# Transformer decoder stack: self and cross attention, sign-weight layer, quantised feed-forward network

A Trainium2 kernel in raw Bass, and a series of changes to it. Each change is traced through the code, then its result is given.

The kernel streams weight and context chunks through a ring of four float32 slots. ScalarE and VectorE split most chunks into a high and a low bfloat16 part, and TensorE multiplies them in three passes. In cross attention, a loop over four batches builds keys and values, and GpSimd copies that batch's queries from `qx` into `qb`. For each of four heads and four row groups, TensorE writes scores to banks 0 to 4, transposes the exponentials through banks 5 and 6, accumulates the output in bank 7 and transposes it into `out_block(u)`, from which `out_hi` and `out_lo` write it back to `qx`. Counting semaphores with thresholds built from the loop indices (`sx_done`, `ex_done`, `px_lo`, `ot_lo` and others) order the engines.

## The inputs

The reference program's inputs, by name, type and shape:

~~~text
x: float32 [4, 64, 1024]
ctx_4096: float32 [4, 1024, 1024]
L0_xattn_x1_scale: float32 [1]
L0_xattn_x1_zp: float32 [1]
L0_xattn_x2_scale: float32 [1]
L0_xattn_x2_zp: float32 [1]
L0_attn_w_qkv: float32 [1536, 1024]
L0_attn_w_o: float32 [1024, 1024]
L0_ffn_weight: float32 [1024, 1024]
L0_ffn_bias: float32 [1024]
L0_ffn_gate_w: float32 [8, 1024]
L0_ffn_in_channel_scale: float32 [8, 1024]
L0_ffn_out_channel_scale: float32 [8, 1024]
L1_xattn_Wq: float32 [1024, 4096]
L1_xattn_Wk: float32 [1024, 512]
L1_xattn_Wv: float32 [1024, 512]
L1_xattn_Wo: float32 [4096, 1024]
L1_attn_w_qkv: float32 [6144, 1024]
L1_attn_w_dense: float32 [1024, 4096]
L1_ffn_gate_qweight: int32 [128, 2752]
L1_ffn_gate_scales: float32 [8, 2752]
L1_ffn_gate_qzeros: int32 [8, 344]
L1_ffn_gate_g_idx: int32 [1024]
L1_ffn_up_qweight: int32 [128, 2752]
L1_ffn_up_scales: float32 [8, 2752]
L1_ffn_up_qzeros: int32 [8, 344]
L1_ffn_up_g_idx: int32 [1024]
L1_ffn_down_qweight: int32 [344, 1024]
L1_ffn_down_scales: float32 [21, 1024]
L1_ffn_down_qzeros: int32 [21, 128]
L1_ffn_down_g_idx: int32 [2752]
~~~

## The kernel

This version passes the check below. Parts that the changes do not touch are left out, as marked.

~~~python
from contextlib import ExitStack
import numpy as np
import concourse.bass as bass
from concourse import mybir
F32 = mybir.dt.float32
BF16 = mybir.dt.bfloat16
I32 = mybir.dt.int32
ALU = mybir.AluOpType
ACT = mybir.ActivationFunctionType
AX = mybir.AxisListType.X
ds = bass.ds
P = 128
B, S, D = 4, 64, 1024
TT = B * S // P
T = B * S
KT = D // P
C = 1024
CH = 2048
NF, NB = 4, 2
EPS = 1e-5
MAGIC = float(3 << 22)
ZC = 128.0
H0, KV0, HD0 = 32, 8, 32
HX, KVX, HDX = 32, 4, 128
GX = HX // KVX
NKX = C + S
KTX = NKX // P + 1
H1, KV1, HD1 = 32, 8, 128
INTER, PACK = 2752, 8
RI = INTER // PACK
RB = [(0, 128), (128, 128), (256, RI - 256)]
GROUPS = 8, INTER // 128
STREAM = [("ctx", 16), ("q0", 4), ("kv0", 2), ("wo0", 4), ("sign", 4), ("kvx", 4), ("qx", 16),
# ... lines 34 to 38 left out
CHUNKS = _n
RESIDENT = FIRST["kvx"], FIRST["kvx"] + 4
def used_before(g):
    return g - min(max(g - RESIDENT[0], 0), 4)
def split_before(g):
    return g - min(max(g - FIRST["sign"], 0), 4)
class Chain:
    def __init__(self, eng, sem):
        self.eng, self.sem, self.n = eng, sem, 0
    def __call__(self, ins):
        ins.then_inc(self.sem, 1)
        self.n += 1
        self.wait()
    def wait(self):
        self.eng.wait_ge(self.sem, self.n)
    def mark(self, ins):
        ins.then_inc(self.sem, 1)
        self.n += 1
def build(nc, stream_d, small_d, ident_d, mask_d, rope_d, blockmask_d, group_of_row_d, x_d, gate0_d, scales0_d,
          bias_d, qw_d, qd_d, sgu_d, sd_d, z_d, ggu_d, gd_d, out_d):
    with ExitStack() as ctx:
        def sb(name, shape, dt):
            return ctx.enter_context(nc.sbuf_tensor(name, shape, dt))
        def sem(name):
            return ctx.enter_context(nc.semaphore(name))
# ... lines 64 to 74 left out
        ps = ctx.enter_context(nc.psum_tensor("ps", [P, 8, 512], F32))
        class Carve:
            def __init__(self, at=0, region=arena):
                self.at, self.region = at // 2, region
            def __call__(self, n, dt=BF16):
                size = n if dt == BF16 else 2 * n
                a = self.region[:, self.at:self.at + size]
                self.at += size
                assert self.at <= self.region.shape[1], self.at * 2
                return a if dt == BF16 else a.bitcast(dt)
# ... lines 85 to 89 left out
        def column(n):
            a = st[:, cols[0]:cols[0] + n]
            cols[0] += n
            assert cols[0] <= 256
            return a
        def bank(i, n=1):
            return ps[:, i:i + n, :].rearrange("p b c -> p (b c)")
# ... lines 97 to 107 left out
        V, A, M, G = nc.vector, nc.scalar, nc.tensor, nc.gpsimd
        dchain, achain, gchain = Chain(V, dve_step), Chain(A, act_step), Chain(G, pool_step)
        def lin(i, step, c):
            return i * step + c
        def landed(eng, g, i=0):
            eng.wait_ge(w_in[g % NF], lin(i, 16, 16 * (g // NF + 1)))
        def split_hi(g, i=0, dst=None):
            landed(A, g, i)
            if dst is None:
                u = used_before(g - 1) if g > RESIDENT[1] or g < RESIDENT[0] else used_before(RESIDENT[0])
                A.wait_ge(w_used, lin(i, 4, u))
                dst = wh[:, g % NB, :]
            A.copy(dst, wf[:, g % NF, :]).then_inc(w_hi, 1)
        def split_lo(g, i=0, hi=None, lo=None):
            hi = wh[:, g % NB, :] if hi is None else hi
            lo = wl[:, g % NB, :] if lo is None else lo
            V.wait_ge(w_hi, lin(i, 4, split_before(g) + 1))
            V.tensor_tensor(lo, wf[:, g % NF, :], hi, ALU.subtract).then_inc(w_lo, 1)
        def sign_chunk(g):
            landed(V, g)
            V.wait_ge(w_used, used_before(g - 1))
            dchain(V.tensor_scalar(wl[:, g % NB, :], wf[:, g % NF, :], 0.0, None, ALU.is_lt))
            V.scalar_tensor_tensor(out=wh[:, g % NB, :], in0=wf[:, g % NF, :], scalar=0.0,
                                   in1=wl[:, g % NB, :], op0=ALU.is_gt, op1=ALU.subtract).then_inc(w_lo, 1)
        PAIRS = ((0, 0), (0, 1), (1, 0))
        def ring(w, g, kts):
            return (wh, wl)[w][:, g % NB, :].rearrange("p (k n) -> p k n", k=kts)
        def natural_chunk(g, lhs, kts, k0, base, width, first, last, i=0, passes=PAIRS):
            M.wait_ge(w_lo, lin(i, 4, g + 1))
            halves = width // 512
            for k in range(kts):
                for t in range(TT):
                    for pi, (a, w) in enumerate(passes):
                        for h in range(halves):
                            ins = M.matmul(bank(base + t * halves + h), lhs(a, k0 + k, t),
                                           ring(w, g, kts)[:, k, h * 512:(h + 1) * 512],
                                           start=(first and k == 0 and pi == 0),
                                           stop=(last and k == kts - 1 and pi == len(passes) - 1),
                                           skip_group_check=True)
            ins.then_inc(w_used, 1)
            return ins
        def open_banks(banks):
            for b in banks:
                M.matmul(bank(b), zeros[:], xTh[:, 0:4, 0:P], start=True, stop=False, skip_group_check=True)
        def xT(a, k, t):
            return (xTh, xTl)[a][:, k, t * P:(t + 1) * P]
        def add_to_x(base, following, n):
            V.wait_ge(w_used, used_before(FIRST[following] if following else CHUNKS))
            V.tensor_tensor(x[:].rearrange("p t c -> p (t c)"), bank(base, 4),
                            x[:].rearrange("p t c -> p (t c)"), ALU.add).then_inc(x_new, 1)
            V.wait_ge(x_new, n - 1)
# ... lines 159 to 162 left out
        def turns_before(k):
            return k + (1 if k > 2 else 0)
# ... lines 165 to 179 left out
        def ln_scalar(k):
            A.wait_ge(ln_var, TT * (k + 1))
            A.activation(std, mean_var[:, :, 1], ACT.Sqrt, bias=epsc).then_inc(ln_std, 1)
# ... lines 183 to 195 left out
        def turn_blocks(t, h):
            return slice(4 * h, 4 * h + 4), slice(t * P, (t + 1) * P)
        def turn_scalar(n):
            for q in range(4):
                ks, cs = turn_blocks(q // 2, q % 2)
                A.wait_ge(tr_done, 4 * n + q + 1)
                A.copy(xTh[:, ks, cs], bank(6 + q % 2).rearrange("p (k c) -> p k c", k=4)).then_inc(tr_hi, 1)
        def turn_vector(n):
            for q in range(4):
                ks, cs = turn_blocks(q // 2, q % 2)
                V.wait_ge(tr_hi, 4 * n + q + 1)
                V.tensor_tensor(xTl[:, ks, cs], bank(6 + q % 2).rearrange("p (k c) -> p k c", k=4),
                                xTh[:, ks, cs], ALU.subtract).then_inc(tr_lo, 1)
        def ready_ln(k):
            return lambda t: M.wait_ge(ln_rows, TT * k + t + 1)
# ... lines 211 to 214 left out
        def rows64(a):
            return a.rearrange("p (h c) -> p h c", c=S)
# ... lines 217 to 228 left out
        def softmax_scalar(prob, n):
            A.wait_ge(sm_in, n + 1)
            A.activation(prob, prob, ACT.Exp).then_inc(sm_exp, 1)
# ... lines 232 to 280 left out
        SCX = float(HDX) ** -0.5
        (q_hi, q_lo, kv_done, kv_hi, kv_lo, sx_done, mx_step, den_step, nmax_ready, ex_done, px_done, px_hi, px_lo, pv_done,
         o_ready, ot_done, ot_hi, ot_lo) = (sem(n) for n in (
             "q_hi", "q_lo", "kv_done", "kv_hi", "kv_lo", "sx_done", "mx_step", "den_step", "nmax_ready", "ex_done", "px_done",
             "px_hi", "px_lo", "pv_done", "o_ready", "ot_done", "ot_hi", "ot_lo"))
        def out_block(u):
            return bank(5 + (3 * (u + 1)) % 2 if u < 3 else 6)[:, 384:512]
        c4 = Carve()
        qk1 = [c4((H1 + KV1) * T).rearrange("p (t h c) -> p t h c", t=TT, h=H1 + KV1) for _ in range(2)]
        def of_batch(a, b, h, n):
            return qk1[a][:, b // 2, h:h + n, :].rearrange("p h (c e) -> p e (h c)", e=2)[:, b % 2, :]
# ... lines 292 to 316 left out
        SB = 688
# ... lines 318 to 320 left out
        NJ = RI
# ... lines 322 to 347 left out
                            rb = (6, 11, 15).index(q)
                            after(3 * jj + rb, rb, jj, i)
            two(0, False)
            with eng.Fori(1, 3) as i:
                two(i, False)
            two(3, True)
        def peeled(eng, n, body):
            body(0)
            with eng.Fori(1, n) as i:
                body(i)
        block = ctx.enter_context(nc.Block())
        @block.sync
        def _(sp):
            sp.dma_start(x[:], x_d).then_inc(x_in, 16)
            for dst, src in ((par, small_d), (ident[:], ident_d), (mask[:], mask_d), (gor, group_of_row_d)):
                sp.dma_start(dst, src).then_inc(const_in, 16)
            def load(g, i=0):
                sp.dma_start(wf[:, g % NF, :], stream_d[ds(lin(i, NF, g), 1)].rearrange("a p n -> (a p) n")
                             ).then_inc(w_in[g % NF], 16)
            for g in range(NF):
                load(g)
            for dst, src in ((rope.rearrange("p a c -> p (a c)"), rope_d), (blockmask, blockmask_d), (bias, bias_d),
                             (scales0[0:8], scales0_d), (gate_f, gate0_d)):
                sp.dma_start(dst, src).then_inc(small_in, 16)
            loops = (CHUNKS - NF) // NF
            def turns(first, times):
                with sp.Fori(0, times) as i:
                    for k in range(NF):
                        sp.wait_ge(w_lo, i * NF + first + k - NF + 1)
                        load(first + k, i)
            before, after = (FIRST["qx"] + 8 - NF) // NF, (FIRST["wox"] + 8) // NF
            turns(NF, before)
            sp.wait_ge(ln_rows, 8)
            sp.dma_start(out_d, x[:]).then_inc(x_saved, 16)
            turns(NF + NF * before, after - before)
            sp.wait_ge(sx_done, B * 16)
            sp.dma_start(x[:], out_d).then_inc(x_back, 16)
            turns(NF + NF * after, (CHUNKS - NF) // NF - after)
            for g in range(CHUNKS - CHUNKS % NF, CHUNKS):
                sp.wait_ge(w_lo, g - NF + 1)
                load(g)
            sp.wait_ge(w_used, used_before(CHUNKS))
            sp.dma_start(qd[:, 0:2, :], qd_d[0:256].rearrange("(r p) n -> p r n", p=P)).then_inc(qd_in, 16)
            sp.dma_start(qd[0:RI - 256, 2, :], qd_d[256:RI]).then_inc(qd_in, 16)
            sp.wait_ge(x_new, 5)
            sp.dma_start(out_d, x[:]).then_inc(out_done, 16)
            sp.wait_ge(out_done, 16)
        @block.gpsimd
        def _(_g):
            G.memset(xTh[:, :, T:T + S], 0.0).then_inc(pads_set, 1)
            G.memset(xTl[:, :, T:T + S], 0.0).then_inc(pads_set, 1)
            G.memset(work[:, :, NKX:KTX * P], 0.0).then_inc(pads_set, 1)
            G.memset(zeros[:], 0.0).then_inc(pads_set, 1)
            G.memset(epsc, EPS).then_inc(pads_set, 1)
            G.wait_ge(x_saved, 16)
            G.wait_ge(q_lo, 16)
            with G.Fori(0, B) as b:
                G.wait_ge(sx_done, b * 16)
                for a in range(2):
                    G.tensor_copy(qb[a].rearrange("p (h c) -> p h c", h=HX), qx[a][:, :, ds(b * S, S)]
                                  ).then_inc(qb_ready, 1)
            G.wait_ge(w_used, used_before(FIRST["qk1"]))
            G.wait_ge(const_in, 64)
            loads = [0]
            def fetch(dst, src):
                G.dma_start(dst, src).then_inc(prep_in, 16)
                loads[0] += 16
                G.wait_ge(prep_in, loads[0])
            gi = s_f[:, 0:512].bitcast(I32)
            gf = s_r[:, 0:512]
            for src, dst, dstz, blocks, groups in ((ggu_d[0], hot[:, 0], hotz[:, 0], 2, GROUPS[0]),
                                                   (ggu_d[1], hot[:, 1], hotz[:, 1], 2, GROUPS[0]),
                                                   (gd_d, hotd, hotdz, 6, GROUPS[1])):
                for q in range(blocks):
                    fetch(gi, src[q * 512:(q + 1) * 512].partition_broadcast(P))
                    gchain(G.tensor_copy(gf, gi))
                    gchain(G.tensor_scalar(s_f[:, 0:512], gf, 0.0, float(groups), ALU.is_lt, ALU.mult))
                    gchain(G.tensor_tensor(gf, gf, s_f[:, 0:512], ALU.add))
                    gchain(G.tensor_scalar(gf, gf, 0.0, float(groups - 1), ALU.max, ALU.min))
                    for d, c in ((dst, 0), (dstz, 1)):
                        ins = G.tensor_scalar(d[:, 4 * q:4 * q + 4, :], gf.rearrange("p (k r) -> p k r", k=4),
                                              gor[:, c:c + 1], None, ALU.is_equal)
                    gchain(ins)
            for src, dst, n, w in [(sgu_d[:, 0], sz[:, 0], INTER, SB), (sgu_d[:, 1], sz[:, 1], INTER, SB), (sd_d, szd, D, 512)]:
                for q in range(n // w):
                    c = slice(q * w, (q + 1) * w)
                    f, rest = s_f[:, 0:w], s_r[:, 0:w]
                    fetch(f[0:96], src[:, c])
                    gchain(G.tensor_copy(dst[0:96, c], f[0:96]))
                    gchain(G.tensor_tensor(rest[0:96], f[0:96], dst[0:96, c], ALU.subtract))
                    gchain(G.tensor_copy(dst[32:64, c], rest[32:64]))
                    gchain(G.tensor_copy(dst[64:96, c], rest[64:96]))
                    gchain(G.tensor_tensor(rest[64:96], rest[64:96], dst[64:96, c], ALU.subtract))
                    gchain(G.tensor_copy(dst[64:96, c], rest[64:96]))
            G.engine_nop().then_inc(parts_ready, 1)
            G.wait_ge(tr_lo, 24)
            G.dma_start(z_codes[96:128], z_d).then_inc(z_in, 16)
            G.wait_ge(av_lo1, 16)
            G.dma_start(qw, qw_d).then_inc(qw_in, 16)
            def low_w(n, s, kt, m, i=0):
                G.wait_ge(wh5, lin(i, 32, n + 1))
                G.tensor_tensor(Wl[:, s, m, kt, :], Wf[:, n % 2, :], Wh[:, s, m, kt, :], ALU.subtract).then_inc(wl5, 1)
            def low_h(n, rb, j, i=0):
                rows = RB[rb][1]
                G.wait_ge(h_hi, lin(i, 6, n + 1))
                G.tensor_tensor(hT[1][0:rows, ds(lin(i, 6, j * 3 + rb), 1), :].rearrange("p a c -> p (a c)"),
                                hrow[0:rows, n % 2, :],
                                hT[0][0:rows, ds(lin(i, 6, j * 3 + rb), 1), :].rearrange("p a c -> p (a c)"),
                                ALU.subtract).then_inc(h_lo, 1)
            ffn_schedule(low_w, low_h, G)
            for u in range(48):
                rows = RB[(u // 2) % 3][1]
                G.wait_ge(whd, u + 1)
                if u >= 3:
                    G.wait_ge(wd_taken, u - 2)
# ... lines 463 to 465 left out
        def _(_m):
# ... lines 467 to 539 left out
                                           pT0[w][:, pair, e * 64:e * 64 + 64], start=(pi == 0), stop=(pi == 2),
                                           skip_group_check=True)
                ins.then_inc(av_done0, 1)
            M.wait_ge(av_lo0, 4)
            for c in range(4):
                natural_chunk(FIRST["wo0"] + c, xT, 2, 2 * c, 4, D, c == 0, c == 3)
            turn_tensor(2, ready_ln(2))
            M.wait_ge(tr_lo, 12)
            M.wait_ge(gate_lo, 1)
            for t in range(TT):
                for k in range(KT):
                    for pi, (a, w) in enumerate(PAIRS):
                        ins = M.matmul(bank(4)[:, t * 8:(t + 1) * 8], xT(a, k, t), gate_w[w][:, k, :],
                                       start=(k == 0 and pi == 0), stop=(k == KT - 1 and pi == 2),
                                       skip_group_check=True)
            ins.then_inc(route_done, 1)
            M.wait_ge(route_ready, 1)
            for t in range(TT):
                ins = M.transpose(bank(5)[0:8, t * P:(t + 1) * P], route[:, t, :], ident[:])
            ins.then_inc(routeT_done, 1)
            M.wait_ge(routeT_ready, 1)
            for t in range(TT):
                for h in range(2):
                    ins = M.matmul(bank(2 * t + h), routeT[0:8, t, :], scales0[0:8, 0, h * 512:(h + 1) * 512],
                                   start=True, stop=True, skip_group_check=True)
            ins.then_inc(in_scale, 1)
            turn_tensor(3, lambda t: M.wait_ge(scaled, t + 1))
            for t in range(TT):
                if t:
                    M.wait_ge(out_scale_kept, 1)
                for h in range(2):
                    ins = M.matmul(bank(4 + h), routeT[0:8, t, :], scales0[0:8, 1, h * 512:(h + 1) * 512],
                                   start=True, stop=True, skip_group_check=True)
                ins.then_inc(out_scale, 1)
            M.wait_ge(tr_lo, 16)
            for c in range(4):
                natural_chunk(FIRST["sign"] + c, xT, 2, 2 * c, 0, D, c == 0, c == 3, passes=((0, 0), (1, 0)))
            turn_tensor(4, ready_ln(3))
            M.wait_ge(tr_lo, 20)
            def heads_chunk(c, g, i, lo_sem):
                M.wait_ge(w_lo, i * 4 + g + 1)
                if c >= 2 or not isinstance(i, int):
                    M.wait_ge(lo_sem, i * 4 + c - 1)
                for n2 in range(2):
                    for k in range(KT):
                        for pi, (a, w) in enumerate(PAIRS):
                            ins = M.matmul(bank(4 + c % 2)[:, n2 * T:(n2 + 1) * T],
                                           ring(w, g, KT)[:, k, n2 * P:(n2 + 1) * P], (xTh, xTl)[a][:, k, 0:T],
                                           start=(k == 0 and pi == 0), stop=(k == KT - 1 and pi == 2),
                                           skip_group_check=True)
                ins.then_inc(w_used, 1)
            def wq(i):
                for c in range(4):
                    heads_chunk(c, FIRST["qx"] + c, i, q_lo)
            peeled(M, 4, wq)
            M.wait_ge(q_lo, 16)
            with M.Fori(0, B) as b:
                M.wait_ge(ex_done, b * 16)
                for c in range(4):
                    g = FIRST["ctxT"] + c
                    M.wait_ge(w_lo, b * 4 + g + 1)
                    if c:
                        M.wait_ge(kv_lo, b * 10 + 2 * c - 1)
                    for h in range(KVX):
                        for k in range(KT):
                            for pi, (a, w) in enumerate(PAIRS):
                                ins = M.matmul(bank(0, 2)[:, h * 256:(h + 1) * 256],
                                               wkv[w][:, k, h * P:(h + 1) * P], ring(a, g, KT)[:, k, :],
                                               start=(k == 0 and pi == 0), stop=(k == KT - 1 and pi == 2),
                                               skip_group_check=True)
                    ins.then_inc(kv_done, 1)
                    if c:
                        M.wait_ge(kv_lo, b * 10 + 2 * c)
                    for kt in range(2):
                        for k in range(KT):
                            for pi, (a, w) in enumerate(PAIRS):
                                ins = M.matmul(bank(2 + kt), ring(a, g, KT)[:, k, kt * P:(kt + 1) * P],
                                               wkv[w][:, k, 512:1024], start=(k == 0 and pi == 0),
                                               stop=(k == KT - 1 and pi == 2), skip_group_check=True)
                    ins.then_inc(w_used, 1)
                for h in range(KVX):
                    for k in range(KT):
                        for pi, (a, w) in enumerate(PAIRS):
                            ins = M.matmul(bank(4)[:, h * S:(h + 1) * S], wkv[w][:, k, h * P:(h + 1) * P],
                                           (xTh, xTl)[a][:, k, ds(b * S, S)],
                                           start=(k == 0 and pi == 0), stop=(k == KT - 1 and pi == 2),
                                           skip_group_check=True)
                ins.then_inc(kv_done, 1)
                for k in range(KT):
                    for pi, (a, w) in enumerate(PAIRS):
                        ins = M.matmul(bank(5), (xTh, xTl)[a][:, k, ds(b * S, P)], wkv[w][:, k, 512:1024],
                                       start=(k == 0 and pi == 0), stop=(k == KT - 1 and pi == 2),
                                       skip_group_check=True)
                ins.then_inc(kv_done, 1)
                M.wait_ge(kv_lo, (b + 1) * 10)
                M.wait_ge(qb_ready, b * 2 + 2)
                def scores(h, u):
                    s = u % 2
                    for a0, n, out in ((0, 512, bank(2 * s)), (512, 512, bank(2 * s + 1)),
                                       (C, S, bank(4)[:, s * S:(s + 1) * S])):
                        for pi, (a, w) in enumerate(PAIRS):
                            ins = M.matmul(out, qb[a][:, ds(h * 8 * S + 2 * u * S, P)],
                                           kx[w][:, ds(h, 1), a0:a0 + n].rearrange("p a n -> p (a n)"),
                                           start=(pi == 0), stop=(pi == 2), skip_group_check=True)
                    ins.then_inc(sx_done, 1)
                def turn_out(h, u):
                    M.wait_ge(o_ready, b * 16 + h * 4 + u + 1)
                    M.transpose(out_block(u), orow[:, u % 2, :], ident[:]).then_inc(ot_done, 1)
                def four(h, last):
                    for u in range(4):
                        M.wait_ge(ex_done, b * 16 + h * 4 + u + 1)
                        for q in range(3):
                            if q == 2:
                                if not (last and u == 3):
                                    scores(h + (u + 1) // 4, (u + 1) % 4)
                                M.wait_ge(px_lo, b * 48 + h * 12 + 3 * u + 1)
                            if q == 1 and u == 0:
                                M.wait_ge(ot_lo, b * 16 + h * 4)
                            for kk in range(1 if q == 2 else 4):
                                kt = 4 * q + kk
                                ins = M.transpose(bank(5 + (3 * u + q) % 2)[:, kk * P:(kk + 1) * P],
                                                  work[:, u % 2, kt * P:(kt + 1) * P], ident[:])
                            ins.then_inc(px_done, 1)
                        if u:
                            turn_out(h, u - 1)
                        M.wait_ge(px_lo, b * 48 + h * 12 + 3 * u + 3)
                        M.wait_ge(ot_lo, b * 16 + h * 4 + u)
                        for kt in range(KTX):
                            for pi, (a, w) in enumerate(PAIRS):
                                ins = M.matmul(bank(7)[:, 0:P], pTx[a][:, kt, :],
                                               vx[w][:, kt, ds(h * P, P)], start=(kt == 0 and pi == 0),
                                               stop=(kt == KTX - 1 and pi == 2), skip_group_check=True)
                        ins.then_inc(pv_done, 1)
                    turn_out(h, 3)
                scores(0, 0)
                with M.Fori(0, KVX - 1) as h:
                    four(h, False)
                four(KVX - 1, True)
            open_banks(range(4))
            M.wait_ge(ot_lo, 64)
            def wo(i):
                for c in range(4):
                    natural_chunk(FIRST["wox"] + c,
                                  lambda a, k, t: qx[a][:, ds(i * 8 + k, 1), t * P:(t + 1) * P].rearrange("p a n -> p (a n)"),
                                  2, 2 * c, 0, D, False, False, i)
            with M.Fori(0, 4) as i:
                wo(i)
            turn_tensor(5, ready_ln(4))
            M.wait_ge(tr_lo, 24)
            def wqk(i):
                for c in range(4):
                    heads_chunk(c, FIRST["qk1"] + c, i, q1_lo)
            peeled(M, 5, wqk)
            for c in range(4):
                natural_chunk(FIRST["v1"] + c, xT, 2, 2 * c, 0, D, c == 0, c == 3)
            M.wait_ge(q1_lo, 20)
            for t in range(TT):
                if t:
                    M.wait_ge(v1_lo, 1)
                for pair in range(16):
                    for e in range(2):
                        b = 2 * t + e
                        for pi, (a, w) in enumerate(PAIRS):
                            ins = M.matmul(bank(4 * (1 - t), 4)[:, pair * P + e * S:pair * P + (e + 1) * S],
                                           of_batch(a, b, 2 * pair, 2), of_batch(w, b, H1 + pair // 2, 1),
                                           start=(pi == 0), stop=(pi == 2), skip_group_check=True)
                ins.then_inc(sc_done1, 1)
            for t in range(TT):
                M.wait_ge(probs_ready, TT + t + 1)
                for q in range(4):
                    n = 4 * t + q
                    if n >= 2:
                        M.wait_ge(pt_lo1, n - 1)
                    for kk in range(4):
                        pair = 4 * q + kk
                        ins = M.transpose(bank(4 + n % 2)[:, kk * P:(kk + 1) * P],
                                          prob1[:, 2 * pair:2 * pair + 2, :].rearrange("p h c -> p (h c)"), ident[:])
                    ins.then_inc(pt_done1, 1)
                for q in range(4):
                    n = 4 * t + q
                    M.wait_ge(pt_lo1, n + 1)
                    if n:
                        M.wait_ge(av_lo1, 2 * n)
                    for e in range(2):
                        for kk in range(4):
                            pair = 4 * q + kk
                            for pi, (a, w) in enumerate(PAIRS):
                                ins = M.matmul(bank(6 + e)[:, kk * P:(kk + 1) * P],
                                               v1[a][64 * e:64 * e + 64, t, (pair // 2) * P:(pair // 2 + 1) * P],
                                               pT1[w][64 * e:64 * e + 64, pair, :], start=(pi == 0), stop=(pi == 2),
                                               skip_group_check=True)
                    ins.then_inc(av_done1, 1)
            open_banks(range(4))
            M.wait_ge(av_lo1, 16)
            def wd(i):
                for c in range(4):
                    natural_chunk(FIRST["wd1"] + c,
                                  lambda a, k, t: qk1[a][:, t, ds(i * 8 + k, 1), :].rearrange("p a n -> p (a n)"),
                                  2, 2 * c, 0, D, False, False, i)
# ... lines 739 to 799 left out
        def _(_a):
            def code_chunk(g):
                landed(A, g)
                A.activation(wf[:, g % NF, :], wf[:, g % NF, :], ACT.Identity, scale=rcp2, bias=par[:, 3:4]
                             ).then_inc(w_hi, 1)
# ... lines 805 to 873 left out
            def heads_out(c, g, i, dst, hi_sem):
                A.wait_ge(w_used, i * 4 + used_before(g + 1))
                A.copy(dst[0][:, ds(i * 8 + 2 * c, 2), :], bank(4 + c % 2).rearrange("p (n c) -> p n c", n=2)
                       ).then_inc(hi_sem, 1)
# ... lines 878 to 881 left out
            with A.Fori(0, B) as b:
# ... lines 883 to 894 left out
                def exponent(h, u):
# ... lines 896 to 899 left out
                    A.activation(work[:, s, C:NKX], bank(4)[:, s * S:(s + 1) * S], ACT.Exp, bias=nmax[:, s:s + 1],
                                 scale=SCX, accum_out=esum[:, s, 1:2]).then_inc(ex_done, 1)
                def out_hi(h, u):
                    A.wait_ge(ot_done, b * 16 + h * 4 + u + 1)
                    A.copy(qx[0][:, ds(h * 8 + 2 * u, 2), ds(b * S, S)],
                           out_block(u).rearrange("p (h c) -> p h c", h=2)
                           ).then_inc(ot_hi, 1)
                def four(h, last):
                    for u in range(4):
                        for q in range(3):
                            A.wait_ge(px_done, b * 48 + h * 12 + 3 * u + q + 1)
                            if q == 2 and u:
                                A.wait_ge(ot_done, b * 16 + h * 4 + u)
                            n = 1 if q == 2 else 4
                            A.copy(pTx[0][:, 4 * q:4 * q + n, :],
                                   bank(5 + (3 * u + q) % 2)[:, 0:n * P].rearrange("p (k c) -> p k c", k=n)
                                   ).then_inc(px_hi, 1)
                        if u:
                            out_hi(h, u - 1)
                        if not (last and u == 3):
                            exponent(h + (u + 1) // 4, (u + 1) % 4)
                    out_hi(h, 3)
# ... lines 922 to 962 left out
            def high_w(n, s, kt, m, i=0):
                A.wait_ge(w5, i * 32 + n + 1)
                if not isinstance(i, int) or i > 0 or n >= 32:
                    A.wait_ge(gu_done, i * 6 + 3 * (n // 16 - 1))
                A.copy(Wh[:, s, m, kt, :], Wf[:, n % 2, :]).then_inc(wh5, 1)
# ... lines 968 to 983 left out
        def _(_v):
# ... lines 985 to 1103 left out
                for q in range(2):
                    V.wait_ge(av_hi0, 2 * t + q + 1)
                    V.tensor_tensor(xTl[:, 4 * q:4 * q + 4, t * P:(t + 1) * P],
                                    bank(2 + q).rearrange("p (k c) -> p k c", k=4),
                                    xTh[:, 4 * q:4 * q + 4, t * P:(t + 1) * P], ALU.subtract).then_inc(av_lo0, 1)
            for g in range(FIRST["wo0"] + 2, FIRST["wo0"] + 4):
                split_lo(g)
            add_to_x(4, "sign", 2)
            V.wait_ge(gate_hi, 1)
            V.tensor_tensor(gate_w[1].rearrange("p k e -> p (k e)"), gate_f, gate_w[0].rearrange("p k e -> p (k e)"),
                            ALU.subtract).then_inc(gate_lo, 1)
            sign_chunk(FIRST["sign"])
            sign_chunk(FIRST["sign"] + 1)
            ln_vector(2)
            turn_vector(2)
            V.wait_ge(route_done, 1)
            logits = bank(4)[:, 0:16].rearrange("p (t e) -> p t e", t=TT)
            dchain(V.tensor_reduce(rt_max, logits, AX, ALU.max))
            V.tensor_tensor(route, logits, rt_max.unsqueeze(2).to_broadcast([P, TT, 8]), ALU.subtract
                            ).then_inc(route_in, 1)
            V.wait_ge(route_exp, 1)
            dchain(V.tensor_reduce(rt_sum, route, AX, ALU.add))
            dchain(V.reciprocal(rt_sum, rt_sum))
            V.tensor_tensor(route, route, rt_sum.unsqueeze(2).to_broadcast([P, TT, 8]), ALU.mult
                            ).then_inc(route_ready, 1)
            V.wait_ge(routeT_done, 1)
            V.tensor_copy(routeT[0:8].rearrange("p t c -> p (t c)"), bank(5)[0:8, 0:T]).then_inc(routeT_ready, 1)
            V.wait_ge(in_scale, 1)
            for t in range(TT):
                V.tensor_tensor(ln[:, t, :], ln[:, t, :], bank(2 * t, 2), ALU.mult).then_inc(scaled, 1)
            turn_vector(3)
            dchain(V.tensor_tensor(x[:], x[:], bias.unsqueeze(1).to_broadcast([P, TT, D]), ALU.add))
            sign_chunk(FIRST["sign"] + 2)
            sign_chunk(FIRST["sign"] + 3)
            for g in range(RESIDENT[0], RESIDENT[1]):
                c = g - RESIDENT[0]
                split_lo(g, hi=wkv[0][:, 2 * c:2 * c + 2, :].rearrange("p k n -> p (k n)"),
                         lo=wkv[1][:, 2 * c:2 * c + 2, :].rearrange("p k n -> p (k n)"))
            V.wait_ge(out_scale_kept, 2)
            V.wait_ge(w_used, used_before(FIRST["kvx"]))
            osf = oscale.rearrange("p t c -> p (t c)")
            dchain(V.tensor_tensor(osf, bank(0, 4), osf, ALU.mult))
            V.tensor_tensor(x[:].rearrange("p t c -> p (t c)"), x[:].rearrange("p t c -> p (t c)"), osf, ALU.add
                            ).then_inc(x_new, 1)
            V.wait_ge(x_new, 2)
            split_lo(RESIDENT[1])
            split_lo(RESIDENT[1] + 1)
            ln_vector(3)
            turn_vector(4)
            def heads_out(c, i, dst, hi_sem, lo_sem):
                V.wait_ge(hi_sem, i * 4 + c + 1)
                V.tensor_tensor(dst[1][:, ds(i * 8 + 2 * c, 2), :], bank(4 + c % 2).rearrange("p (n c) -> p n c", n=2),
                                dst[0][:, ds(i * 8 + 2 * c, 2), :], ALU.subtract).then_inc(lo_sem, 1)
            with V.Fori(0, 4) as i:
                for c in range(4):
                    split_lo(FIRST["qx"] + c + 2, i)
                    heads_out(c, i, qx, q_hi, q_lo)
            with V.Fori(0, B) as b:
                for c in range(4):
                    V.wait_ge(kv_hi, b * 10 + 2 * c + 1)
                    kc = slice(c * 256, (c + 1) * 256)
                    V.tensor_tensor(kx[1][:, :, kc], bank(0, 2).rearrange("p (h c) -> p h c", h=KVX), kx[0][:, :, kc],
                                    ALU.subtract).then_inc(kv_lo, 1)
                    split_lo(FIRST["ctxT"] + c + 2, b)
                    V.wait_ge(kv_hi, b * 10 + 2 * c + 2)
                    V.tensor_tensor(vx[1][:, 2 * c:2 * c + 2, :], bank(2, 2).rearrange("p (k n) -> p k n", k=2),
                                    vx[0][:, 2 * c:2 * c + 2, :], ALU.subtract).then_inc(kv_lo, 1)
                V.wait_ge(kv_hi, b * 10 + 9)
                V.tensor_tensor(kx[1][:, :, C:NKX], bank(4)[:, 0:KVX * S].rearrange("p (h c) -> p h c", h=KVX),
                                kx[0][:, :, C:NKX], ALU.subtract).then_inc(kv_lo, 1)
                V.wait_ge(kv_hi, b * 10 + 10)
                V.tensor_tensor(vx[1][:, KTX - 1, :], bank(5), vx[0][:, KTX - 1, :], ALU.subtract).then_inc(kv_lo, 1)
                def maxima(h, u):
                    s = u % 2
                    V.wait_ge(sx_done, b * 16 + h * 4 + u + 1)
                    V.tensor_reduce(mx[:, s:s + 1], bank(2 * s, 2), AX, ALU.max)
                    V.tensor_reduce(mx2[:, s:s + 1], bank(4)[:, s * S:(s + 1) * S], AX, ALU.max).then_inc(mx_step, 1)
                    V.wait_ge(mx_step, b * 16 + h * 4 + u + 1)
                    V.tensor_scalar(nmax[:, s:s + 1], mx[:, s:s + 1], mx2[:, s:s + 1], -SCX, ALU.max, ALU.mult
                                    ).then_inc(nmax_ready, 1)
                def out_lo(h, u):
                    V.wait_ge(ot_hi, b * 16 + h * 4 + u + 1)
                    o = (slice(None), ds(h * 8 + 2 * u, 2), ds(b * S, S))
                    V.tensor_tensor(qx[1][o], out_block(u).rearrange("p (h c) -> p h c", h=2), qx[0][o],
                                    ALU.subtract).then_inc(ot_lo, 1)
                def four(h, last):
                    for u in range(4):
                        s = u % 2
                        for q in range(3):
                            if q == 2 and not (last and u == 3):
                                maxima(h + (u + 1) // 4, (u + 1) % 4)
                            V.wait_ge(px_hi, b * 48 + h * 12 + 3 * u + q + 1)
                            if q == 2 and u:
                                V.wait_ge(ot_hi, b * 16 + h * 4 + u)
                            n = 1 if q == 2 else 4
                            V.tensor_tensor(pTx[1][:, 4 * q:4 * q + n, :],
                                            bank(5 + (3 * u + q) % 2)[:, 0:n * P].rearrange("p (k c) -> p k c", k=n),
                                            pTx[0][:, 4 * q:4 * q + n, :], ALU.subtract).then_inc(px_lo, 1)
                        if u:
                            out_lo(h, u - 1)
                        V.tensor_tensor(den[:, s:s + 1], esum[:, s, 0:1], esum[:, s, 1:2], ALU.add
                                        ).then_inc(den_step, 1)
                        V.wait_ge(den_step, b * 32 + h * 8 + 2 * u + 1)
                        V.reciprocal(rden[:, s:s + 1], den[:, s:s + 1]).then_inc(den_step, 1)
                        V.wait_ge(den_step, b * 32 + h * 8 + 2 * u + 2)
                        V.wait_ge(pv_done, b * 16 + h * 4 + u + 1)
                        V.tensor_scalar(orow[:, s, :], bank(7)[:, 0:P], rden[:, s:s + 1], None,
                                        ALU.mult).then_inc(o_ready, 1)
                    out_lo(h, 3)
                maxima(0, 0)
                with V.Fori(0, KVX - 1) as h:
                    four(h, False)
                four(KVX - 1, True)
            with V.Fori(0, 4) as i:
                for c in range(4):
# ... lines 1219 to 1264 left out
            for j in range(PACK):
                dchain(V.tensor_scalar(z_temp[96:128, 0:P], z_codes[96:128, 2 * RI:2 * RI + P], 4 * j, 15,
                                       ALU.logical_shift_right, ALU.bitwise_and))
                dchain(V.tensor_scalar(szd[96:128].rearrange("p (c j) -> p j c", j=PACK)[:, j, :],
                                       z_temp[96:128, 0:P], 1.0, None, ALU.add))
            V.engine_nop().then_inc(z_ready, 1)
            with V.Fori(0, 3) as i:
                for c in range(4):
# ... lines 1273 to 1289 left out
            def dchain5(n, i, ins, k):
                ins.then_inc(dq_step, 1)
                V.wait_ge(dq_step, i * 64 + 2 * n + k)
# ... lines 1293 to 1320 left out
def permuted(a):
    g, n = a.shape
    return np.ascontiguousarray(a.reshape(g, n // PACK, PACK).transpose(0, 2, 1).reshape(g, n))
# ... lines 1324 to 1326 left out
    def natural(w, kts):
        k, n = w.shape
        out.append(w.reshape(k // (P * kts), kts, P, n).transpose(0, 2, 1, 3).reshape(-1, P, kts * n))
    def blocks(w):
        k, n = w.shape
        out.append(w.reshape(KT, P, n // 256, 256).transpose(2, 1, 0, 3).reshape(-1, P, CH))
# ... lines 1333 to 1353 left out
    def thrice(s):
        g, n = s.shape
        out = np.zeros((96, n), s.dtype)
        for part in range(3):
            out[32 * part:32 * part + g] = s
        return out
    def padded(z, width):
        out = np.zeros((32, width), z.dtype)
        out[0:z.shape[0], 0:z.shape[1]] = z
        return out
# ... lines 1364 to 1395 left out
def kernel(**inputs):
# ... lines 1397 to 1400 left out
    args = [nc.dram_tensor(f"in_{n}", a.shape, mybir.dt.from_np(a.dtype), kind="ExternalInput").ap()
            for n, a in arrays.items()]
    args.append(nc.dram_tensor("y", (P, TT, D), F32, kind="ExternalOutput").ap())
# ... lines 1404 to 1407 left out
~~~

## The check

Each version is built for the chip and then run in the instruction-level simulator with its race detector on. The run must end, and the outputs must be finite and agree with the reference within bounds. A version can fail by a data race (a PSUM bank conflict among them), a semaphore race, a deadlock, NaN or inf, wrong values, a read of memory that it has not written, or a refusal by the build. The simulator fills memory that was never written with NaN and refuses most reads of bytes that still belong to an earlier tile.

## Change 1, to the kernel above

~~~diff
--- before.py
+++ after.py
@@ -402,7 +402,7 @@
             G.wait_ge(x_saved, 16)
             G.wait_ge(q_lo, 16)
             with G.Fori(0, B) as b:
-                G.wait_ge(sx_done, b * 16)
+                G.wait_ge(ot_lo, b * 16 + 1)
                 for a in range(2):
                     G.tensor_copy(qb[a].rearrange("p (h c) -> p h c", h=HX), qx[a][:, :, ds(b * S, S)]
                                   ).then_inc(qb_ready, 1)
@@ -654,7 +654,7 @@
                                     scores(h + (u + 1) // 4, (u + 1) % 4)
                                 M.wait_ge(px_lo, b * 48 + h * 12 + 3 * u + 1)
                             if q == 1 and u == 0:
-                                M.wait_ge(ot_lo, b * 16 + h * 4)
+                                M.wait_ge(ot_lo, b * 16 + h * 4 + 1)
                             for kk in range(1 if q == 2 else 4):
                                 kt = 4 * q + kk
                                 ins = M.transpose(bank(5 + (3 * u + q) % 2)[:, kk * P:(kk + 1) * P],
@@ -663,7 +663,7 @@
                         if u:
                             turn_out(h, u - 1)
                         M.wait_ge(px_lo, b * 48 + h * 12 + 3 * u + 3)
-                        M.wait_ge(ot_lo, b * 16 + h * 4 + u)
+                        M.wait_ge(ot_lo, b * 16 + h * 4 + u + 1)
                         for kt in range(KTX):
                             for pi, (a, w) in enumerate(PAIRS):
                                 ins = M.matmul(bank(7)[:, 0:P], pTx[a][:, kt, :],
@@ -676,7 +676,7 @@
                     four(h, False)
                 four(KVX - 1, True)
             open_banks(range(4))
-            M.wait_ge(ot_lo, 64)
+            M.wait_ge(ot_lo, 65)
             def wo(i):
                 for c in range(4):
                     natural_chunk(FIRST["wox"] + c,
@@ -1158,6 +1158,7 @@
                 for c in range(4):
                     split_lo(FIRST["qx"] + c + 2, i)
                     heads_out(c, i, qx, q_hi, q_lo)
+            V.engine_nop().then_inc(ot_lo, 1)
             with V.Fori(0, B) as b:
                 for c in range(4):
                     V.wait_ge(kv_hi, b * 10 + 2 * c + 1)
~~~

This adds a VectorE `engine_nop` that increments `ot_lo` before the batch loop, raises TensorE's three shown `ot_lo` thresholds by one, and makes GpSimd wait for `ot_lo` instead of `sx_done` before copying `qb`. Two things are to be checked: whether each raised threshold still names the same `out_lo`, and whether GpSimd's new wait covers earlier reads of `qb` and is met without TensorE needing `qb_ready` first.

The nop stands in front of VectorE's batch loop, so the first count of `ot_lo` is the nop's, and `out_lo(h, u)` of batch b brings it to b * 16 + h * 4 + u + 2. The threshold `b * 16 + h * 4 + 1` therefore names the previous head's `out_lo(h - 1, 3)`. `b * 16 + h * 4 + u + 1` names the `out_lo` one row group back, and 65 is the nop plus 4 × 16. Each wait names the same `out_lo`.

`qb` is read by the `scores` matmuls. At b = 0 there is no earlier read. At b ≥ 1 the count needs `out_lo(3, 3)` of the batch before, which waits for `ot_hi`, which waits for `ot_done` from `turn_out(3, 3)`. TensorE issues that after `scores(3, 3)`, and the Trainium skill (TensorE: Matmul & The Clock Gate) keeps matmuls in program order, so all reads are over. The chain holds no batch b work. From TensorE the nop needs only work up to the end of `wq`, issued before `M.wait_ge(qb_ready, b * 2 + 2)`, so no circle forms.

Verdict: it passes the check.

Result: the version passed the check.

## Change 2, on top of change 1

~~~diff
--- before.py
+++ after.py
@@ -594,7 +594,7 @@
             peeled(M, 4, wq)
             M.wait_ge(q_lo, 16)
             with M.Fori(0, B) as b:
-                M.wait_ge(ex_done, b * 16)
+                M.wait_ge(ot_lo, b * 16 + 1)
                 for c in range(4):
                     g = FIRST["ctxT"] + c
                     M.wait_ge(w_lo, b * 4 + g + 1)
~~~

This makes TensorE begin each batch by waiting for `ot_lo` at `b * 16 + 1` instead of `ex_done` at `b * 16`. Two things are to be checked: whether that `ot_lo` count implies that ScalarE's `exponent` calls have finished reading banks 0 to 4, and whether the count is reached, in the first batch included, without work that TensorE issues after the wait.

The last activation of `exponent` reads `bank(4)` and increments `ex_done`. In the batch before, TensorE's `four(KVX - 1, True)` waits at u = 3 for `ex_done` at (b - 1) * 16 + 16, which is the b * 16 that the removed line asked for. It issues `turn_out(3, 3)` only after that. `ot_done` then releases `out_hi(3, 3)`, `ot_hi` releases `out_lo(3, 3)`, and `ot_lo` becomes b * 16 + 1. VectorE's `maxima(3, 3)`, which also reads the score banks, stands earlier in VectorE's FIFO queue than `out_lo(3, 3)`. The new count implies that these reads of banks 0 to 4 are over.

At b = 0 the single count is the nop's. VectorE reaches it after the sixteen `heads_out` calls, which feed on `wq`, and TensorE runs `peeled(M, 4, wq)` and `M.wait_ge(q_lo, 16)` before the loop. At b ≥ 1 every link back from `out_lo(3, 3)` is batch b - 1 work, issued ahead of the wait. TensorE's need for `qb_ready` comes later in the body, so the count is always reached.

Verdict: it passes the check.

Result: the version passed the check.

## Change 3, on top of change 2

~~~diff
--- before.py
+++ after.py
@@ -402,7 +402,7 @@
             G.wait_ge(x_saved, 16)
             G.wait_ge(q_lo, 16)
             with G.Fori(0, B) as b:
-                G.wait_ge(ot_lo, b * 16 + 1)
+                G.wait_ge(sx_done, b * 16)
                 for a in range(2):
                     G.tensor_copy(qb[a].rearrange("p (h c) -> p h c", h=HX), qx[a][:, :, ds(b * S, S)]
                                   ).then_inc(qb_ready, 1)
~~~

This makes GpSimd wait for `sx_done` at `b * 16` instead of `ot_lo` at `b * 16 + 1` before it copies a batch's queries into `qb`. Two things are to be checked: whether that `sx_done` count covers every earlier `scores` read of `qb`, and whether the previous batch's `out_hi` and `out_lo` writes to `qx` stay clear of the slice being copied.

`scores` reads `qb`, and its last matmul increments `sx_done`. A batch calls it once as `scores(0, 0)` and once in each of the sixteen (h, u) turns except the last, which is 16 times. Matmuls complete in program order, so b * 16 means that `scores(3, 3)` of batch b - 1 and everything before it has read `qb`. Batch b cannot add counts early, because TensorE first waits for `qb_ready` at b * 2 + 2, both of GpSimd's copies. Every earlier read is covered, and b = 0 has none.

That count comes at u = 2 of the last head, with the outputs for u = 1, 2 and 3 still to be written to `qx`. `out_hi` and `out_lo` write `ds(b * S, S)` with their own batch's index, columns 64(b - 1) to 64b - 1. The copy reads columns 64b to 64b + 63, so no element is shared. The queries it reads were finished by `heads_out`, whose sixteen low halves each follow `q_hi` and are awaited by `G.wait_ge(q_lo, 16)`.

Verdict: it passes the check.

Result: the version passed the check.

## Change 4, on top of change 2

~~~diff
--- before.py
+++ after.py
@@ -676,7 +676,7 @@
                     four(h, False)
                 four(KVX - 1, True)
             open_banks(range(4))
-            M.wait_ge(ot_lo, 65)
+            M.wait_ge(ot_lo, 64)
             def wo(i):
                 for c in range(4):
                     natural_chunk(FIRST["wox"] + c,
~~~

This lowers from 65 to 64 the `ot_lo` count that TensorE waits for between `open_banks` and the `wo` loop. Two things are to be checked: whether the `w_lo` waits in `natural_chunk` order the last `out_hi` and `out_lo` writes to `qx` before `wo` reads those blocks, and whether the last `out_lo` has read bank 6 before `turn_tensor(5)` writes it.

The nop and 4 × 16 `out_lo` make 65 increments, so 64 leaves out only `out_lo(3, 3)` of batch 3, which itself waits for `out_hi(3, 3)` through `ot_hi`. Both write blocks 24 + 6 and 24 + 7 of `qx`. `wo` reads blocks i * 8 + k, so 30 and 31 come only at i = 3, c = 3, behind a `w_lo` wait for `FIRST["wox"] + 16`. VectorE's batch loop ends its splits at chunk `FIRST["ctxT"] + 17`, count `FIRST["ctxT"] + 18`. Sixteen `ctxT` chunks precede `wox`, so at least 14 more counts follow `out_lo(3, 3)` in VectorE's FIFO queue. Here at least 13 splits stand between `out_lo(3, 3)` and the split that gives the awaited count, so that count comes after `out_lo(3, 3)` in that queue. The blocks are written before they are read.

`open_banks(range(4))` and `wo`, with base 0, write banks 0 to 3 only. `turn_tensor(5, ready_ln(4))` stands after the last `wo` chunk in TensorE's program, so it is behind the same `w_lo` wait, and `out_lo(3, 3)` has left bank 6 by then.

Verdict: it passes the check.

Result: the version passed the check.
